# A change to a kernel

A Trainium2 kernel in raw Bass. Each change is traced through the code before it is run; then its result is given, and at the end why.

## The inputs

From the reference program:

~~~python
kernel_name = 'mk_perceiver_d4_seqx_r4_8d9d63'
~~~

The reference program's inputs, by name, type and shape:

~~~text
x: float32 [16, 64, 256]
ctx_1024: float32 [16, 1601, 256]
mask_Bx1x1xS2_fk0: float32 [16, 1, 1, 1601]
mask_BxS2_ik0: int32 [16, 1601]
L0_xattn_Wq: float32 [256, 256]
L0_xattn_bq: float32 [256]
L0_xattn_Wk: float32 [256, 256]
L0_xattn_bk: float32 [256]
L0_xattn_Wv: float32 [256, 256]
L0_xattn_bv: float32 [256]
L0_xattn_Wo: float32 [256, 256]
L0_xattn_bo: float32 [256]
L0_attn_qkv_w: float32 [768, 256]
L0_attn_proj_w: float32 [256, 256]
L0_attn_proj_b: float32 [256]
L0_attn_slopes: float32 [16]
L0_ffn_gate_w: float32 [64, 256]
L0_ffn_gate_bias: float32 [64]
L0_ffn_Wg: float32 [64, 176, 256]
L0_ffn_Wu: float32 [64, 176, 256]
L0_ffn_Wd: float32 [64, 256, 176]
L0_ffn_Sg: float32 [352, 256]
L0_ffn_Su: float32 [352, 256]
L0_ffn_Sd: float32 [256, 352]
L1_xattn_Wq: float32 [256, 256]
L1_xattn_bq: float32 [256]
L1_xattn_Wk: float32 [256, 256]
L1_xattn_bk: float32 [256]
L1_xattn_Wv: float32 [256, 256]
L1_xattn_bv: float32 [256]
L1_xattn_Wo: float32 [256, 256]
L1_xattn_bo: float32 [256]
L1_attn_Wq: float32 [256, 1024]
L1_attn_Wk: float32 [256, 1024]
L1_attn_Wv: float32 [256, 1024]
L1_attn_Wo: float32 [1024, 256]
L1_ffn_fast_b: float32 [16, 16]
L1_ffn_w_fc: float32 [1024, 256]
L1_ffn_w_proj: float32 [256, 1024]
L1_ffn_u: float32 [1024, 16]
L1_ffn_v: float32 [16, 256]
L1_ffn_gate: float32 []
L2_xattn_Wq: float32 [256, 256]
L2_xattn_bq: float32 [256]
L2_xattn_Wk: float32 [256, 256]
L2_xattn_bk: float32 [256]
L2_xattn_Wv: float32 [256, 256]
L2_xattn_bv: float32 [256]
L2_xattn_Wh: float32 [256, 256]
L2_xattn_bh: float32 [256]
L2_attn_lower_bound: float32 [256]
L2_attn_W_in: float32 [256, 768]
L2_attn_b_in: float32 [768]
L2_attn_W_out: float32 [256, 256]
L2_attn_b_out: float32 [256]
L2_attn_gamma: float32 [256]
L2_attn_beta: float32 [256]
L2_ffn_router_w: float32 [256, 14]
L2_ffn_w1: float32 [14, 256, 512]
L2_ffn_b1: float32 [14, 512]
L2_ffn_w2: float32 [14, 512, 256]
L2_ffn_b2: float32 [14, 256]
L3_xattn_Wq: float32 [256, 256]
L3_xattn_bq: float32 [256]
L3_xattn_Wk: float32 [256, 256]
L3_xattn_bk: float32 [256]
L3_xattn_Wv: float32 [256, 256]
L3_xattn_bv: float32 [256]
L3_xattn_Wo: float32 [256, 256]
L3_xattn_bo: float32 [256]
L3_attn_Wq: float32 [256, 256]
L3_attn_bq: float32 [256]
L3_attn_Wk: float32 [256, 256]
L3_attn_bk: float32 [256]
L3_attn_Wv: float32 [256, 256]
L3_attn_bv: float32 [256]
L3_ffn_W1: float32 [1024, 256]
L3_ffn_b1: float32 [1024]
L3_ffn_W2: float32 [256, 1024]
L3_ffn_b2: float32 [256]
L3_ffn_scale: float32 []
~~~

## The kernel

This version passes the check below. Parts that the changes do not touch are left out, as marked.

~~~python
from collections import namedtuple
from contextlib import ExitStack, contextmanager
import numpy as np
import concourse.bass as bass
from concourse import mybir
F32 = mybir.dt.float32
I32 = mybir.dt.int32
F32R = mybir.dt.float32r
ALU = mybir.AluOpType
ACT = mybir.ActivationFunctionType
AX = mybir.AxisListType
P = 128
B, S, D = 16, 64, 256
TOK = B * S
TILES = TOK // P
KC = D // P
HALF = 512
CTX = 1601
# ... lines 19 to 28 left out
        block = mem.enter_context(nc.Block())
# ... lines 30 to 34 left out
class Net:
    def __init__(self, nc, dram, ctx):
# ... lines 37 to 54 left out
        self.ps = [whole[i // 2][:, (i % 2) * 1024:(i % 2) * 1024 + 1024] for i in range(4)]
# ... lines 56 to 74 left out
    def bank(self, i):
        return self.ps[i // 2][:, (i % 2) * 512:(i % 2) * 512 + 512]
# ... lines 77 to 80 left out
        def _(sp):
            sp.dma_start(net.x[:], d["x"].rearrange("(t p) n -> p t n", p=P)).then_inc(loaded, 16)
            sp.dma_start(net.ident[:], d["ident"]).then_inc(loaded, 16)
            sp.dma_start(net.stack2[:], d["stack2"]).then_inc(loaded, 16)
            sp.dma_start(net.parity[:], d["parity"]).then_inc(loaded, 16)
            sp.wait_ge(loaded, 64)
        @block.vector
        def _(dve):
            nc.vector.memset(net.eps[:], EPS).then_inc(eps_set, 1)
            nc.vector.memset(net.ones[:], 1.0).then_inc(eps_set, 1)
            dve.wait_ge(eps_set, 2)
# ... lines 92 to 102 left out
        def _(sp):
            sp.dma_start(gb[:, 0:KC], d[gamma]).then_inc(cols, 16)
            sp.dma_start(gb[:, KC:2 * KC], d[beta]).then_inc(cols, 16)
            net.load_next(sp, *ahead)
        @block.vector
        def _(dve):
            for t in range(TILES):
                nc.vector.bn_stats(stats[:, t, :], src[:, t, :]).then_inc(chain, 1)
            for t in range(TILES):
                dve.wait_ge(chain, t + 1)
                nc.vector.bn_aggr(mv[:, t, :], stats[:, t, :]).then_inc(stats_ready, 1)
            dve.wait_ge(std_ready, 1)
            nc.vector.reciprocal(rstd[:], std[:]).then_inc(chain, 1)
            dve.wait_ge(chain, TILES + 1)
            for t in range(TILES):
                nc.vector.tensor_scalar(xn[:, t, :], src[:, t, :], mv[:, t, 0:1], rstd[:, t:t + 1],
                                        ALU.subtract, ALU.mult).then_inc(xn_ready, 1)
        @block.scalar
        def _(act):
            act.wait_ge(stats_ready, TILES)
            nc.scalar.activation(std[:], mv[:, :, 1], ACT.Sqrt, bias=net.eps[:, 0:1]).then_inc(std_ready, 1)
            act.wait_ge(cols, 32)
            for t in range(TILES):
                act.wait_ge(turned, t + 1)
                for c in range(KC):
                    last = nc.scalar.activation(net.xnT[:, c, t * P:(t + 1) * P], net.bank(t % 8)[:, c * P:(c + 1) * P],
                                                ACT.Identity, scale=gb[:, c:c + 1], bias=gb[:, KC + c:KC + c + 1])
                last.then_inc(taken, 1)
        @block.tensor
        def _(pe):
            for t in range(TILES):
                pe.wait_ge(xn_ready, t + 1)
                for c in range(KC):
                    last = nc.tensor.transpose(net.bank(t % 8)[:, c * P:(c + 1) * P],
                                               xn[:, t, c * P:(c + 1) * P], net.ident[:])
                last.then_inc(turned, 1)
Add = namedtuple("Add", "w bias chunks src w_sb ahead", defaults=(KC, None, None, True))
Query = namedtuple("Query", "w bias wk mask m_rows")
def refresh(net, tag, add=None, query=None, xn=None):
# ... lines 142 to 170 left out
            def _(sp):
                sp.dma_start(wq[:], d[query.w].rearrange("(c p) n -> p c n", p=P)).then_inc(wq_in, 16)
                sp.dma_start(col[:], d[query.bias]).then_inc(wq_in, 16)
                if mask:
                    sp.dma_start(m[:].bitcast(I32) if mask == "mask_int" else m[:], d[mask]).then_inc(mask_in, 16)
                net.load_keys(sp, query.wk)
                if mask:
                    sp.wait_ge(m_high, 1)
                    sp.wait_ge(m_low, 1)
                    sp.dma_start(query.m_rows[:, 0:2], m_parts[:].bitcast(F32)).then_inc(stored, 16)
                    sp.dma_start(query.m_rows[:, 2], m[:]).then_inc(stored, 16)
                    sp.wait_ge(stored, 32)
        if add and add.bias:
            @block.gpsimd
            def _(pool):
                pool.wait_ge(net.next_in, net.next_count)
                for t in range(TILES):
                    nc.gpsimd.tensor_tensor(net.x[:, t, :], net.x[:, t, :], net.next_b[:], ALU.add).then_inc(biased, 1)
# ... lines 189 to 283 left out
def cross_attention(net, tag, wk, bk, wv, bv, qT, m_rows, ahead):
# ... lines 285 to 299 left out
    with ExitStack() as mem, stage(nc, names) as (
# ... lines 301 to 309 left out
        raw = net.sb(tag + "_raw", [P, CTX], ctx=mem)
# ... lines 311 to 332 left out
        def staged(b, k):
            if k == 0:
                return even_raw
            return raw[:] if b else first_raw
# ... lines 337 to 399 left out
        def _(pool):
            if masked:
                nc.gpsimd.memset(side[:].bitcast(F32), 1.0).then_inc(side_set, 1)
            for u in range(2):
                nc.gpsimd.memset(v[:, u].rearrange("p t (h w) -> p (t h) w", w=WINDOW)[:, :, 16:32], 1.0).then_inc(sums_set, 1)
            pool.wait_ge(low_done, 2)
            for b in range(1, B):
                for k in range(KC):
                    pool.wait_ge(high_done, 2 * b + k + 1)
                    nc.gpsimd.tensor_tensor(cl[:, b % 2, k, 0:CTX], staged(b, k), ch[:, b % 2, k, 0:CTX],
                                            ALU.subtract).then_inc(low_done, 1)
        @block.tensor
        def _(pe):
# ... lines 413 to 465 left out
            def weigh(k):
                half, part = (k // 2 - 1) // 2, (k // 2 - 1) % 2
                u, c, bank = half // KC % 2, half % KC, sets[k % 2][0]
                lo, hi = PARTS[part]
# ... lines 470 to 478 left out
            def project_v(k):
# ... lines 480 to 484 left out
                for t in range(lo, hi):
                    w = P if t < KEY_TILES - 1 else LAST_KEYS
                    for c in range(KC):
                        for m, (x, y) in enumerate(((ch, wh), (cl, wh), (ch, wl))):
# ... lines 489 to 491 left out
            def project_k(k):
# ... lines 493 to 498 left out
                for i in range(KC):
                    for n, (w, x) in enumerate(((wh, ch), (wl, ch), (wh, cl))):
# ... lines 501 to 538 left out
        def _(dve):
# ... lines 540 to 564 left out
            def take_weighed(k):
                n = k // 2 - 1
                half, part = n // 2, n % 2
# ... lines 568 to 570 left out
                if part == 0:
# ... lines 572 to 638 left out
            for n, k in enumerate((1, 0)):
# ... lines 640 to 692 left out
            rotary_computed(net, tag, chunks, wts, (qT, kT))
        else:
            rotary_moved(net, tag, chunks, wts, (qT, kT))
        attend_pairs(net, tag, width, chunks, wts[-1], extra_bias, qT, kT, ahead)
def rotary_computed(net, tag, chunks, wts, outs):
    nc, d = net.nc, net.dram
    UNITS = [(t, c, h) for t in range(2) for c in range(chunks) for h in range(2)]
    with ExitStack() as mem, stage(nc, "wq_in wk_in tab_in full taken rotated") as (
            block, wq_in, wk_in, tab_in, full, taken, rotated):
        w = net.sb(tag + "_w", [P, 4, KC, chunks * P], ctx=mem)
        tabs = net.sb(tag + "_rope", [P, 2, S], ctx=mem)
        part = net.sb(tag + "_part", [P, 2, 2, HALF], ctx=mem)
        @block.sync
        def _(sp):
            for n in range(4):
                sp.dma_start(w[:, n], d[wts[n]].rearrange("(c p) n -> p c n", p=P)).then_inc((wq_in, wk_in)[n // 2], 16)
            sp.dma_start(tabs[:], d[tag + "_rope"]).then_inc(tab_in, 16)
        @block.tensor
        def _(pe):
            for n, (t, c, h) in enumerate(UNITS):
                if c == h == 0:
                    pe.wait_ge((wq_in, wk_in)[t], 32)
                if n >= 4:
                    pe.wait_ge(taken, 2 * (n - 3))
                for r in range(2):
                    for k in range(KC):
                        last = nc.tensor.matmul(net.bank(2 * (n % 4) + r), w[:, 2 * t + r, k, c * P:(c + 1) * P],
                                                net.xnT[:, k, h * HALF:(h + 1) * HALF], start=(k == 0), stop=(k == KC - 1))
                last.then_inc(full, 1)
        @block.vector
        def _(dve):
            dve.wait_ge(tab_in, 16)
            for n, (t, c, h) in enumerate(UNITS):
                dve.wait_ge(full, n + 1)
                if n >= 2:
                    dve.wait_ge(rotated, n - 1)
                for r in range(2):
                    nc.vector.tensor_tensor(part[:, n % 2, r].rearrange("p (b s) -> p b s", s=S),
                                            net.bank(2 * (n % 4) + r).rearrange("p (b s) -> p b s", s=S),
                                            spread(tabs[:, r:r + 1], (P, B // 2, S)), ALU.mult).then_inc(taken, 1)
        @block.gpsimd
        def _(pool):
            for n, (t, c, h) in enumerate(UNITS):
                pool.wait_ge(taken, 2 * n + 2)
                nc.gpsimd.tensor_tensor(outs[t][:, c, h * HALF:(h + 1) * HALF], part[:, n % 2, 0], part[:, n % 2, 1],
                                        ALU.add).then_inc(rotated, 1)
def rotary_moved(net, tag, chunks, wts, outs):
    nc, d = net.nc, net.dram
    UNITS = [(t, c) for t in range(2) for c in range(chunks)]
    HALF_HEAD = 32
    BLOCKS = P // HALF_HEAD
    RING = 3
    names = "wq_in wk_in tab_in full raw_ready multiplied turned_done rotated " + " ".join(f"swapped{r}" for r in range(RING))
    with ExitStack() as mem, stage(nc, names) as (
            block, wq_in, wk_in, tab_in, full, raw_ready, multiplied, turned_done, rotated, *swapped):
        w = net.sb(tag + "_w", [P, 2, KC, chunks * P], ctx=mem)
        tabs = net.sb(tag + "_rope", [P, 2, S], ctx=mem)
        raw = net.sb(tag + "_raw", [P, RING, TOK], ctx=mem)
        swap = net.sb(tag + "_swap", [P, RING, TOK], ctx=mem)
        part = net.sb(tag + "_part", [P, RING, 2, TOK], ctx=mem)
        def by_batch(a):
            return a.rearrange("p (b s) -> p b s", s=S)
        def table(r):
            return spread(tabs[:, r:r + 1], (P, B, S))
        @block.sync
        def _(sp):
            for t in range(2):
                sp.dma_start(w[:, t], d[wts[t]].rearrange("(c p) n -> p c n", p=P)).then_inc((wq_in, wk_in)[t], 16)
            sp.dma_start(tabs[:], d[tag + "_rope"]).then_inc(tab_in, 16)
            for n in range(len(UNITS)):
                u = n % RING
                sp.wait_ge(raw_ready, n + 1)
                if n >= RING:
                    sp.wait_ge(turned_done, n - RING + 1)
                for k in range(BLOCKS):
                    to, of = k * HALF_HEAD, (k ^ 1) * HALF_HEAD
                    sp.dma_start(swap[to:to + HALF_HEAD, u], raw[of:of + HALF_HEAD, u]).then_inc(swapped[u], 16)
        @block.tensor
        def _(pe):
            for n, (t, c) in enumerate(UNITS):
                if c == 0:
# ... lines 774 to 779 stand in the diff
                                                net.xnT[:, k, h * HALF:(h + 1) * HALF], start=(k == 0), stop=(k == KC - 1))
                last.then_inc(full, 1)
        @block.scalar
        def _(act):
            for n in range(len(UNITS)):
# ... lines 785 to 814 stand in the diff
    F = BLOCKS * width
    N = B // 2
    names = ("w_in tab_in masked bias_ready v_full v_ready s_full biased maxed soft p_ready turned pt_ready o_full added "
             "inverted o_ready back_turned done")
    with ExitStack() as mem, stage(nc, names) as (
            block, w_in, tab_in, masked, bias_ready, v_full, v_ready, s_full, biased, maxed, soft, p_ready, turned, pt_ready,
            o_full, added, inverted, o_ready, back_turned, done):
        w = net.qT[:].rearrange("p c n -> p (c n)")[:, 0:2 * KC * F].rearrange("p (o c n) -> p o c n", o=2, c=KC)
        v = net.sb(tag + "_v", [P, B, F], ctx=mem)
        dist = net.sb(tag + "_dist", [P, S], ctx=mem)
        sc = net.sb(tag + "_s", [P, 2, HEADS, S], ctx=mem)
        mx = net.sb(tag + "_mx", [P, HEADS], ctx=mem)
        sums = net.sb(tag + "_sum", [P, HEADS], ctx=mem)
        rs = net.sb(tag + "_rs", [P, 2, HEADS], ctx=mem)
        pT = net.sb(tag + "_pT", [P, BLOCKS, P], ctx=mem)
        o = net.sb(tag + "_o", [P, 2, BLOCKS, width], ctx=mem)
        x_ps = net.ps[2]
        o_ps = net.ps[3].rearrange("p (o n) -> p o n", o=2)[:, :, 0:F]
        if extra_bias == "alibi":
            slopes = net.sb(tag + "_slopes", [P, HEADS], ctx=mem)
            bias = net.sb(tag + "_bias", [P, HEADS, S], ctx=mem)
            qm = net.sb(tag + "_qm", [P, 2, chunks, TOK], ctx=mem)
            s_ps = net.quads[0][:, :, 0:4 * S].rearrange("p j (h s) -> p j h s", s=S)
        else:
            s_ps = net.ps[0].rearrange("p (j h s) -> p j h s", j=2, s=S)
        def place(h):
            if extra_bias == "alibi":
                return h % 8 // 2, h // 8 * 2 + h % 2
            return h % 2, h // 2
        def per_head(a):
            return spread(a.unsqueeze(2), (P, HEADS, S))
        @block.sync
        def _(sp):
            for half in range(2):
                sp.dma_start(w[:, half], d[wv][half].rearrange("(c p) n -> p c n", p=P)).then_inc(w_in, 16)
            sp.dma_start(dist[:], d[tag + "_dist"]).then_inc(tab_in, 16)
            if extra_bias == "alibi":
                sp.dma_start(slopes[:], spread(d["slopes"], (P, HEADS))).then_inc(tab_in, 16)
            net.load_next(sp, *ahead)
        @block.tensor
        def _(pe):
            def scores(n):
                if n:
                    pe.wait_ge(biased, n)
                elif extra_bias == "alibi":
                    pe.wait_ge(masked, 2)
                for h in range(HEADS):
                    j, at = place(h)
                    for e in range(2):
                        tok = slice((2 * n + e) * S, (2 * n + e + 1) * S)
                        if extra_bias == "alibi":
                            r = slice(32 * j, 32 * j + 32)
                            left, right = qm[r, h % 2, h // 8, tok], kT[r, h // 8, tok]
                        else:
                            r = slice(64 * j, 64 * j + 64)
                            left, right = qT[r, at, tok], kT[r, at, tok]
                        last = nc.tensor.matmul(s_ps[e * S:(e + 1) * S, j, at], left, right, start=True, stop=True)
                last.then_inc(s_full, 1)
            def values(b):
                for half in range(2):
                    for k in range(KC):
                        last = nc.tensor.matmul(net.bank(b % 8)[half * S:(half + 1) * S, 0:F], net.xnT[:, k, b * S:(b + 1) * S],
                                                w[:, half, k], start=(k == 0), stop=(k == KC - 1))
                last.then_inc(v_full, 1)
            def turn(n):
                pe.wait_ge(p_ready, n + 1)
                if n >= 2:
                    pe.wait_ge(done, n - 1)
                flat = sc[:, n % 2].rearrange("p h s -> p (h s)")
                for i in range(BLOCKS):
                    last = nc.tensor.transpose(x_ps[:, i * P:(i + 1) * P], flat[:, i * P:(i + 1) * P], net.ident[:])
                last.then_inc(turned, 1)
            def attend(n):
                pe.wait_ge(pt_ready, n + 1)
                pe.wait_ge(v_ready, 2 * n + 2)
                if n:
                    pe.wait_ge(o_ready, n)
                for i in range(BLOCKS):
                    for e in range(2):
                        for half in range(2):
# ... lines 895 to 923 left out
        def _(dve):
            def shift_scores(n):
# ... lines 926 to 933 left out
                else:
                    nc.vector.scalar_tensor_tensor(sc[:, u], net.ps[0].rearrange("p (h s) -> p h s", s=S), 0.125,
# ... lines 936 to 991 left out
def causal_attention(net, tag):
# ... lines 993 to 995 left out
    with ExitStack() as mem, stage(nc, names) as (
# ... lines 997 to 1012 left out
        outs = [net.bank(t % 4)[:, 0:D] for t in range(TILES)]
        @block.sync
        def _(sp):
            sp.dma_start(w[:, 1], d["L3_attn_Wk"].rearrange("(c p) n -> p c n", p=P)).then_inc(wk_in, 16)
            sp.dma_start(w[:, 0], d["L3_attn_Wq"].rearrange("(c p) n -> p c n", p=P)).then_inc(wq_in, 16)
            sp.dma_start(cols[:, 0], d["L3_attn_bq"]).then_inc(bias_in, 16)
            sp.dma_start(cols[:, 1], d["L3_attn_bk"]).then_inc(bias_in, 16)
            sp.dma_start(w[:, 2], d["L3_attn_Wv"].rearrange("(c p) n -> p c n", p=P)).then_inc(wv_in, 16)
            sp.dma_start(bvb[:], spread(d["L3_attn_bv"], (P, D))).then_inc(bias_in, 16)
            sp.dma_start(mask[:], d["causal"]).then_inc(bias_in, 16)
        @block.tensor
        def _(pe):
            def project(h):
                tok = slice(h * HALF, (h + 1) * HALF)
                for i, n in enumerate((1, 0)):
# ... lines 1028 to 1057 left out
            def attend(t):
# ... lines 1059 to 1064 left out
                nc.tensor.matmul(outs[t], pT[:, t], v[:, t], start=True, stop=True).then_inc(o_full, 1)
# ... lines 1066 to 1084 left out
        def _(dve):
# ... lines 1086 to 1097 left out
            def add(t):
                dve.wait_ge(o_full, t + 1)
                dve.wait_ge(inverted, t + 1)
                nc.vector.scalar_tensor_tensor(net.x[:, t], outs[t], total[:, 1, t:t + 1], net.x[:, t], ALU.mult,
# ... lines 1102 to 1119 left out
        def _(act):
            def take(h):
                for i, n in enumerate((1, 0)):
# ... lines 1123 to 1167 left out
        def _(sp):
            sp.dma_start(w[:], d["gate_wT"].rearrange("(c p) n -> p c n", p=P)).then_inc(w_in, 16)
            sp.dma_start(gb[:], spread(d["gate_bias"], (P, E))).then_inc(w_in, 16)
            sp.dma_start(tri[:], spread(d["tri8"].unsqueeze(0), (P, G, G))).then_inc(w_in, 16)
        @block.tensor
        def _(pe):
            pe.wait_ge(w_in, 48)
            for t in range(TILES):
                for k in range(KC):
                    last = nc.tensor.matmul(net.bank(0)[:, t * E:(t + 1) * E], net.xnT[:, k, t * P:(t + 1) * P], w[:, k],
                                            start=(k == 0), stop=(k == KC - 1))
            last.then_inc(logits, 1)
        @block.scalar
        def _(act):
            act.wait_ge(logits, 1)
            nc.scalar.activation(score[:].rearrange("p t e -> p (t e)"), net.bank(0), ACT.Sigmoid).then_inc(sig, 1)
# ... lines 1184 to 1218 left out
def routed_experts(net, tag, xn, score, mask, x_rows, y_rows):
# ... lines 1220 to 1226 left out
    SHARED = 2 * TILES
    UNITS = SHARED + ROUTED_TILES
# ... lines 1229 to 1232 left out
    with ExitStack() as mem, stage(nc, names) as (
# ... lines 1234 to 1239 left out
        before = net.sb(tag + "_before", [P, P], ctx=mem)
# ... lines 1241 to 1274 left out
        table = net.bank(0)[:, 0:P]
# ... lines 1276 to 1326 left out
        def _(pe):
# ... lines 1328 to 1368 left out
            def index(t):
                pe.wait_ge(ones_made, 2 * t + 2)
                for k in range(K):
                    last = nc.tensor.matmul(table, of_row[:, t % 2, k], of_tile[:, t % 2, k], start=(t == k == 0),
# ... lines 1373 to 1381 left out
            for n in range(-3, UNITS):
                if SHARED <= n + 3 < UNITS:
                    turn(n + 3)
                if 0 <= n + 2 < UNITS:
# ... lines 1386 to 1388 left out
                if 0 <= n + 1 < UNITS:
# ... lines 1390 to 1393 left out
        def _(dve):
# ... lines 1395 to 1441 left out
            def index():
                dve.wait_ge(ones_used, TILES)
                link(nc.vector.scalar_tensor_tensor(spare[:], table, 0.0, pair[:, PAIRED + P:], ALU.is_equal, ALU.mult))
                link(nc.vector.scalar_tensor_tensor(to_pair[:], table, -1.0, spare[:], ALU.add, ALU.add))
# ... lines 1446 to 1473 left out
            for n in range(-3, UNITS):
                if SHARED <= n + 3 < UNITS:
# ... lines 1476 to 1480 left out
                if 0 <= n + 2 < UNITS:
# ... lines 1482 to 1498 left out
        def _(act):
# ... lines 1500 to 1509 left out
            for n in range(-3, UNITS):
                if 0 <= n + 2 < UNITS:
                    silu(n + 2)
                if 0 <= n + 1 < UNITS:
# ... lines 1514 to 1529 left out
        before = net.sb(tag + "_before", [P, P], ctx=mem)
# ... lines 1531 to 1584 left out
        def _(pool):
            nc.gpsimd.memset(zero[:], 0.0).then_inc(zero_set, 1)
            pool.wait_ge(cleared, 16)
            pool.wait_ge(slots_known, 1)
            for t in range(TILES):
                pool.indirect_dma_start(x_rows, bass.IndirectOffsetOnAxis(ap=slot_i[:, t:t + 1], axis=0), xn[:, t, :],
                                        None).then_inc(scattered, 16)
            pool.wait_ge(stored, 16 * TOP1_TILES)
            for t in range(TILES):
                pool.indirect_dma_start(yt[:, t, :], None, y_rows,
                                        bass.IndirectOffsetOnAxis(ap=slot_i[:, t:t + 1], axis=0)).then_inc(back[t], 16)
# ... lines 1596 to 1719 left out
def ternary_hidden(net, tag, wprT):
# ... lines 1721 to 1726 left out
    with ExitStack() as mem, stage(nc, names) as (
# ... lines 1728 to 1742 left out
        def part(n, h):
# ... lines 1744 to 1746 left out
        def _(sp):
            for n, name in enumerate(("L1_ffn_w_fc", "L1_ffn_w_proj")):
                rows = d[name].rearrange("(t p) n -> p t n", p=P)
                for h in range(2):
                    sp.dma_start(w[n][:, part(n, h)], rows[:, part(n, h)]).then_inc(w_in[n][h], 16)
                if n == 0:
                    sp.dma_start(v[:], d["L1_ffn_v"]).then_inc(rank_in, 16)
                    sp.dma_start(fbT[:], d["L1_ffn_fbT"]).then_inc(rank_in, 16)
                    sp.dma_start(uT[:], d["L1_ffn_uT"]).then_inc(rank_in, 16)
                    sp.dma_start(gate[:], spread(d["L1_ffn_gate"], (R, 1))).then_inc(rank_in, 16)
        @block.vector
        def _(dve):
# ... lines 1759 to 1763 left out
            def rounded(n, h):
                s = part(n, h)
# ... lines 1766 to 1775 left out
            for h in range(2):
                rounded(0, h)
                qh = q[0][:, part(0, h)]
                nc.vector.tensor_tensor(qh, qh, w[0][:, part(0, h)], ALU.add).then_inc(fc_rounded, 1)
# ... lines 1780 to 1887 left out
        def _(sp):
            w_rows = d["L2_attn_W_in"].rearrange("(c p) n -> p c n", p=P)
            sp.dma_start(w[:, :, 4 * P:], w_rows[:, :, 4 * P:]).then_inc(w_in, 16)
            sp.dma_start(bcols[:], d["L2_attn_b_in"]).then_inc(tables_in, 16)
            sp.dma_start(lb[:], d["L2_attn_lb"]).then_inc(tables_in, 16)
            sp.wait_ge(w_in, 16)
            sp.dma_start(w[:, :, 0:4 * P], w_rows[:, :, 0:4 * P]).then_inc(w_in, 16)
# ... lines 1895 to 1913 left out
        def _(act):
            act.wait_ge(tables_in, 32)
            for n in range(12):
                c, tok = FORGET_FIRST[n // 2], slice((n % 2) * HALF, (n % 2 + 1) * HALF)
                act.wait_ge(made, n + 1)
                nc.scalar.activation(net.actT[:, c, tok], net.bank(n % 8), ACT.Silu if c < 2 else ACT.Sigmoid,
                                     bias=bcols[:, c:c + 1]).then_inc(taken, 1)
            for t in range(TILES):
                act.wait_ge(turned, t + 1)
                nc.scalar.activation(y[:, t, :], net.bank(t)[:, 0:D], ACT.Copy).then_inc(y_taken, 1)
# ... lines 1924 to 1965 left out
        def _(pool):
            pool.wait_ge(u_ready, 4)
            nc.gpsimd.tensor_copy(half_at(rev, 1, B - 1), half_at(u, 1, B - 1)).then_inc(pool_step, 1)
            for n in range(1, B):
                m = B - 1 - n
                pool.wait_ge(pool_step, n)
                nc.gpsimd.tensor_tensor(ptmp[:], half_lam_at(1, m), half_at(rev, 1, m + 1), ALU.mult).then_inc(pool_mul, 1)
                pool.wait_ge(pool_mul, n)
                nc.gpsimd.tensor_tensor(half_at(rev, 1, m), ptmp[:], half_at(u, 1, m), ALU.add).then_inc(pool_step, 1)
def lora_ffn(net, tag, out):
# ... lines 1976 to 1978 left out
    with ExitStack() as mem, stage(nc, names) as (
# ... lines 1980 to 2018 left out
        def _(pool):
            nc.gpsimd.memset(pick_e2[:], 0.0).then_inc(cleared, 1)
            nc.gpsimd.memset(pick_g[:], 0.0).then_inc(cleared, 1)
            pool.wait_ge(bias_in, 16)
            for t in range(TILES):
                nc.gpsimd.tensor_tensor(net.x[:, t, :], net.x[:, t, :], b2[:], ALU.add).then_inc(biased, 1)
        @block.vector
        def _(dve):
# ... lines 2027 to 2046 left out
            for n, (pick, first, picked) in enumerate(((pick_e2, 9, e2_picked), (pick_g, 10, g_picked))):
# ... lines 2048 to 2146 left out
        def _(act):
            act.wait_ge(table_in, 80)
            for h in range(2):
                for c in range(8):
                    act.wait_ge(made, 8 * h + c + 1)
                    nc.scalar.activation(net.actT[:, c, h * HALF:(h + 1) * HALF], hidden_bank(h, c // 4, c % 4), ACT.Gelu,
                                         bias=b1[:, c:c + 1]).then_inc(taken, 1)
# ... lines 2154 to 2160 left out
        def _(sp):
            for t in range(TILES):
                sp.wait_ge(taken, t + 1)
                for e in range(2):
                    sp.dma_start(scratch[2 * t + e].rearrange("h s f -> s h f"),
                                 a[e * S:(e + 1) * S, t, :].rearrange("p (h f) -> p h f", f=16)).then_inc(stored, 16)
            sp.wait_ge(stored, 32 * TILES)
            flat = scratch.rearrange("b h s f -> (b h s f)").rearrange("(t p n) -> p t n", p=P, n=D)
            sp.dma_start(r[:], flat).then_inc(loaded, 16)
        @block.tensor
        def _(pe):
            for t in range(TILES):
                for c in range(KC):
                    last = nc.tensor.transpose(net.bank(t)[:, c * P:(c + 1) * P], net.actT[:, c, t * P:(t + 1) * P],
                                               net.ident[:])
                last.then_inc(turned, 1)
            pe.wait_ge(loaded, 16)
            pe.wait_ge(taken, TILES)
            for t in range(TILES):
                for c in range(KC):
                    last = nc.tensor.transpose(net.bank(t)[:, c * P:(c + 1) * P], r[:, t, c * P:(c + 1) * P], net.ident[:])
                last.then_inc(turned_back, 1)
        @block.scalar
        def _(act):
            for t in range(TILES):
                act.wait_ge(turned, t + 1)
                nc.scalar.activation(a[:, t, :], net.bank(t)[:, 0:D], ACT.Copy).then_inc(taken, 1)
            for t in range(TILES):
                act.wait_ge(turned_back, t + 1)
                nc.scalar.activation(net.actT[:, 0:KC, t * P:(t + 1) * P],
                                     net.bank(t)[:, 0:D].rearrange("p (c n) -> p c n", c=KC), ACT.Copy).then_inc(taken_back, 1)
def program(nc, dram, out, only=None):
    with ExitStack() as ctx:
        net = Net(nc, dram, ctx)
# ... lines 2195 to 2249 left out
ROUTED_TILES = (TOK * 8 + 64 * (P - 1)) // P
# ... lines 2251 to 2314 left out
        both = np.concatenate([gate.transpose(0, 2, 1), up.transpose(0, 2, 1)], 2).reshape(n, KC, P, 352)
        both = both.transpose(0, 2, 1, 3).reshape(n, P, -1)
# ... lines 2317 to 2368 left out
~~~

## The check

Each version is built for the chip and then run in the instruction-level simulator with its race detector on. The run must end, and the outputs must be finite and agree with the reference within bounds. A version can fail by a data race, a semaphore race, a deadlock, NaN or inf, wrong values, a read of memory that it has not written, or a refusal by the build. The simulator fills memory that was never written with NaN and refuses most reads of bytes that still belong to an earlier tile.

## Change 1, to the kernel above

~~~diff
--- before.py
+++ after.py
@@ -774,6 +774,7 @@
                     pe.wait_ge((wq_in, wk_in)[t], 16)
                 if n >= 4:
                     pe.wait_ge(raw_ready, n - 3)
+                    pe.wait_ge(multiplied, n - 3)
                 for h in range(2):
                     for k in range(KC):
                         last = nc.tensor.matmul(net.bank(2 * (n % 4) + h), w[:, t, k, c * P:(c + 1) * P],
@@ -785,30 +786,29 @@
                 u = n % RING
                 act.wait_ge(full, n + 1)
                 if n >= RING:
-                    act.wait_ge(multiplied, n - RING + 1)
                     act.wait_ge(swapped[u], 16 * BLOCKS * (n // RING))
                 nc.scalar.activation(raw[:, u], net.ps[n % 4], ACT.Copy).then_inc(raw_ready, 1)
         @block.vector
         def _(dve):
             dve.wait_ge(tab_in, 16)
-            for n in range(len(UNITS) + 1):
+            for n in range(len(UNITS) + 2):
                 if n < len(UNITS):
-                    dve.wait_ge(raw_ready, n + 1)
+                    dve.wait_ge(full, n + 1)
                     if n >= RING:
                         dve.wait_ge(rotated, n - RING + 1)
-                    nc.vector.tensor_tensor(by_batch(part[:, n % RING, 0]), by_batch(raw[:, n % RING]), table(0),
+                    nc.vector.tensor_tensor(by_batch(part[:, n % RING, 0]), by_batch(net.ps[n % 4]), table(0),
                                             ALU.mult).then_inc(multiplied, 1)
-                if n:
+                if 1 <= n <= len(UNITS):
                     m = n - 1
                     dve.wait_ge(swapped[m % RING], 16 * BLOCKS * (m // RING + 1))
                     nc.vector.tensor_tensor(by_batch(part[:, m % RING, 1]), by_batch(swap[:, m % RING]), table(1),
                                             ALU.mult).then_inc(turned_done, 1)
-        @block.gpsimd
-        def _(pool):
-            for n, (t, c) in enumerate(UNITS):
-                pool.wait_ge(multiplied, n + 1)
-                pool.wait_ge(turned_done, n + 1)
-                nc.gpsimd.tensor_tensor(outs[t][:, c], part[:, n % RING, 0], part[:, n % RING, 1], ALU.add).then_inc(rotated, 1)
+                if n >= 2:
+                    m = n - 2
+                    t, c = UNITS[m]
+                    dve.wait_ge(turned_done, m + 1)
+                    nc.vector.tensor_tensor(outs[t][:, c], part[:, m % RING, 0], part[:, m % RING, 1], ALU.add).then_inc(rotated, 1)
+            dve.wait_ge(rotated, len(UNITS))
 def attend_pairs(net, tag, width, chunks, wv, extra_bias, qT, kT, ahead):
     nc, d = net.nc, net.dram
     BLOCKS = HEADS // 2
~~~

### Trace

1. The hunks in order.
   - `rotary_moved`, tensor engine: adds `pe.wait_ge(multiplied, n - 3)` for n >= 4. Touches PSUM `net.ps[n % 4]` (banks 2*(n%4) and 2*(n%4)+1).
   - Scalar: drops `act.wait_ge(multiplied, n - RING + 1)` before the write of `raw[:, u]`.
   - Vector: the loop runs to `len(UNITS) + 2`; the first multiply waits on `full` instead of `raw_ready` and reads `net.ps[n % 4]` instead of `raw`. The guard of the second multiply becomes `1 <= n <= len(UNITS)`.
   - GpSimd block removed; its add moves to Vector, two trips late, with `turned_done` as its wait and `rotated` as its count. A final `dve.wait_ge(rotated, len(UNITS))` is added.

2. PSUM slot reuse. Unit 4 writes `net.ps[0]`, last used by unit 0. PE waits for `raw_ready` >= 1 and `multiplied` >= 1, so the copy and multiply of unit 0 are complete. For n = 7 both waits are 4, covering units 0 to 3 while the overwritten slot is unit 3's. The last n has the same distance of four. No write overtakes either reader.

3. Does the dropped scalar wait leave `raw` exposed? Its old purpose was the vector read `by_batch(raw[:, n % RING])`, which is gone. The remaining readers are the four DMAs into `swap`. At n = 3, u = 0, ACT waits `swapped[0]` >= 64, which is 16 * 4 * 1: all four DMAs of unit 0 have landed. At n = 6 it waits for 128. Unit 3's DMAs cannot add to `swapped[0]` before `raw_ready` reaches 4, which follows that wait, so full counts do not mix units. The removed wait had no other job.

4. `swap` reuse. SP at n = 3 waits `turned_done` >= 1, so the vector read of `swap[:, 0]` for unit 0 is over. At n = 4 it waits for 2, which releases slot 1. Unaltered in meaning.

5. Vector trips.
   - n = 0: `full` >= 1, multiply 0 writes `part[0,0]`.
   - n = 1: multiply 1, then `swapped[0]` >= 64 and turn 0 writes `part[0,1]`.
   - n = 2: multiply 2, turn 1, then `turned_done` >= 1 and add 0 gives `rotated` = 1.
   - n = 3: `rotated` >= 1 was already issued at n = 2; multiply 3 reuses `part[0,0]` after add 0.
   - n = 4: `rotated` >= 2 was issued at n = 3.

   Let L be the number of units. Trip L does turn L-1 and add L-2; trip L+1 does only add L-1. Turn m = n-1 reuses a slot last read by add m-3 = n-4, covered by `rotated` >= n-2. On trip L, where that wait is skipped, trip L-1 already waited for `rotated` >= L-3, which covers add L-4, the one needed.

6. Is add m's read of `part[..., 0]` ordered after multiply m, when it waits only on `turned_done`? Turn m is issued on the same engine after multiply m. The Trainium skill's PSUM page calls the Vector queue strict FIFO, but its Vector page warns that back-to-back instructions are no read-after-write fence. Here the wait is for the completion of turn m, a later instruction in that FIFO, and other vector work also stands between. Stale reads are the adjacent, unwaited case, so this closes.

7. Could the shift of the add deadlock? At trip n, `full` = n+1 needs PE unit n, which needs `multiplied` and `raw_ready` at n-3. ACT unit n-4 needs the DMAs of unit n-7 when that exists; SP for that unit needs turn n-10. Each edge goes to an earlier unit. Turn n-1 follows multiply n, yet its DMAs need only raw copy n-1, and that copy needs the DMAs of n-4. No cycle appears. The final wait equals L adds, and the adds count exactly L.

8. Operand legality. `net.ps[n % 4]` is 1024 fp32 columns, split by `by_batch` into 16 by 64, matching `table(0)` spread to (P, B, S). One input is PSUM, the other SBUF, so the limit of one PSUM tensor input holds. The scalar copy already takes the whole `net.ps[n % 4]`. The moved add has two SBUF inputs starting at the same partition and writes the same `outs[t][:, c]`. `net.ps[n % 4]` is written under that name's banks by the `net.bank(2 * (n % 4) + h)` matmuls before `full`.

9. Both consumers of one PSUM slot. Scalar: `act.wait_ge(full, n + 1)`, then `nc.scalar.activation(raw[:, u], net.ps[n % 4], ACT.Copy)`. Vector: `dve.wait_ge(full, n + 1)`, then `tensor_tensor(..., by_batch(net.ps[n % 4]), table(0), ...)`. Is there any order between these two reads?
   - Unit 0: ACT needs only `full` >= 1; DVE needs `tab_in` >= 16 and `full` >= 1. Once the table has landed, both are released by one increment and read banks 0 and 1 on all 128 partitions.
   - Unit 3: ACT adds `swapped[0]` >= 64; DVE adds `rotated` >= 1. Add 0 stands behind turn 0, which waits for those same swaps, so neither wait orders ACT's read of `net.ps[3]` against DVE's read of it.
   - The old `dve.wait_ge(raw_ready, n + 1)` put DVE after ACT's copy; it is gone. The new PE wait orders only the later overwrite.

10. Does read against read matter? The Trainium skill's PSUM page says any two different engines on the same bank and 32-partition quadrant at once raise `PSUM_COLLISION`, ScalarE read with VectorE read included, and that colliding readers mostly get wrong data. All four quadrants of both banks are shared here. The bytes are only read, so a detector that looks solely for a write in the pair would stay silent; under the bank rule the pair is an unordered conflict from the first unit.

11. Other accesses of these banks: PE on unit n+1 writes a different pair, and step 2 guards the overwrite. The block has no other PSUM user.

12. Weighing. Counts, ring reuse, the moved add and liveness all close. The one open fault is step 9: two engines reading the same PSUM banks with no ordering wait, present at unit 0 and repeated for every unit. The forecast is a PSUM bank conflict between Scalar and Vector. The remaining doubt is whether the check's detector reports a pair in which both accesses are reads; if it does not, the values are right and the version passes.

Verdict before the run: it fails with a data race (chance of passing: 40 in 100).

### Result

The version failed with a data race.

~~~text
PsumBankConflict: PSUM bank conflict (core 0): Activation READ(banks0) and the earlier DVE READ(banks0) both use PSUM bank 0, partitions 0-31, and nothing orders them: the earlier instruction is DVE instruction #3177 and engine Activation is only synchronized with DVE instructions through #3176.
Prior Instruction I-35213 : DVE TensorTensor wait:S[full_34963]>=1 out=[dt.float32@a1_part_set:[[6144, 128], [1, 1024]]] in=[dt.float32@banks0_set:[[2048, 128], [1, 1024]], dt.float32@a1_rope_set:[[128, 128], [0, 16], [1, 64]]] op=AluOpType.mult  update:S[multiplied_34965]++1
Current Instruction I-35165 : ACT Activation wait:S[full_34963]>=1 out=[dt.float32@a1_raw_set:[[3072, 128], [1, 1024]]] in=[dt.float32@banks0_set:[[2048, 128], [1, 1024]], 0, 1, 0] func=ActivationFunctionType.Copy  update:S[raw_ready_34964]++1
~~~

## Trying a fix

Step 9 found this fault. DVE #3177 is the multiply reading `banks0`, and the Activation copy reads the same bank. Both wait only on `full` >= 1; Activation knows DVE only through #3176. Restoring the `raw_ready` wait puts each multiply after its copy.

~~~diff
--- before.py
+++ after.py
@@ -794,5 +794,5 @@
             for n in range(len(UNITS) + 2):
                 if n < len(UNITS):
-                    dve.wait_ge(full, n + 1)
+                    dve.wait_ge(raw_ready, n + 1)
                     if n >= RING:
                         dve.wait_ge(rotated, n - RING + 1)
~~~

`raw_ready` >= n + 1 means that the copy of unit n has finished, and that copy itself waited for `full` >= n + 1, so both bank order and data follow. Copy n needs only the swaps of unit n - 3, whose slot was released by turn n - 6, so no cycle arises. PE still waits for both readers. The remaining doubt is a hidden fault in the moved add, whose own waits appear sufficient. Chance of passing: 92 in 100.

The patched version passed the check.

The run confirms that the restored order cures the fault; the patched version was not run on a chip. It gives up the multiply's freedom to run before or beside the copy of the same unit. "Both wait only on `full` >= 1" omits Vector's `tab_in` wait, and "needs only the swaps" omits `full`, hence the tensor engine's waits. Alternatively, Scalar could wait for `multiplied` at n + 1 before its copy, without a cycle.

## Why change 1 failed

The Trainium skill's PSUM page gives the rule: two engines on one bank and quadrant collide, two reads included. It measured `PSUM_COLLISION` and mostly wrong read data for overlapping Scalar and Vector reads, so a chip run could end so (not run for this kernel). Before the change the multiply read `raw` in SBUF, so in this stage ACT alone read those banks.

The trace in hindsight. Step 9 decided it: it set the two `full` waits side by side and found no order from unit 0, the unit the message names. Step 10 supplied the rule for two reads. One clause of step 7 is false: the DMAs of unit n-1 do not need only raw copy n-1, since SP also waits on `turned_done` for turn n-4 where that exists; that edge goes to an earlier unit too, so the step's conclusion stands. The doubt in steps 10 and 12, whether the checker reports a pair of reads, is settled: it does. Step 6's closure on Vector queue order is not contradicted by the patched version, which keeps the moved add with the same `turned_done` wait; that pass settles nothing about the chip.

To carry over. When a change makes a second engine read a PSUM slot directly, look for a wait that orders it against every access, reads included, that the first engine makes to the same bank and 32-partition quadrant; a shared wait on the producing matmul gives no such order.
